# A change to a kernel

A Trainium2 kernel in raw Bass. Each change is traced through the code before it is run; then its result is given, and at the end why.

## The inputs

The reference program's inputs, by name, type and shape:

~~~text
L0_attn_hidden_states: float32 [4, 256, 256]
L0_attn_position_ids: int32 [4, 256]
L0_attn_q_w: float32 [256, 256]
L0_attn_k_w: float32 [256, 256]
L0_attn_v_w: float32 [256, 256]
L0_attn_o_w: float32 [256, 256]
L0_attn_W1: float32 [32, 8, 8]
L0_attn_b1: float32 [32, 1, 8]
L0_attn_ttt_norm_weight: float32 [32, 8]
L0_attn_ttt_norm_bias: float32 [32, 8]
L0_attn_ttt_lr_weight: float32 [32, 1, 256]
L0_attn_ttt_lr_bias: float32 [32, 1]
L0_attn_learnable_token_idx: float32 [16]
L0_attn_post_norm_weight: float32 [256]
L0_attn_post_norm_bias: float32 [256]
L0_ffn_router_gate: float32 [8, 256]
L0_ffn_expert_gate_up: float32 [8, 256, 256]
L0_ffn_expert_down: float32 [8, 128, 256]
~~~

## The kernel

This version passes the check below. Parts that the changes do not touch are left out, as marked.

~~~python
import concourse.bass as bass
from concourse import mybir
from contextlib import ExitStack
F32 = mybir.dt.float32
U32 = mybir.dt.uint32
ALU = mybir.AluOpType
ACT = mybir.ActivationFunctionType
AX = mybir.AxisListType
P = 128
B, L, HS = 4, 256, 256
NH, HD, K = 32, 8, 16
NG = 8
GT = L // NG
KC = HS // P
HH = P // HD
C1 = HD + 1
NE, NI = 8, 128
NF = 2 * B
NS = NF * NE // 2
SLOTS = [0, 3, 5, 5, 5, 5, 5, 4]
SMALL_WIDTHS = dict(ident=P, gam_row=HS, w0=C1 * HD, gam=HD, bet=HD, lrb=1, lti=K, inv=K, bet_row=HS, iota=NE, bmask=4,
                    cmask=4, mask_tok=GT, mask_last=GT, post_w=KC, post_b=KC, sel=P)
SMALL, SMALL_N = {}, 0
# ... lines 24 to 26 left out
EARLY_N = SMALL["bet_row"][0]
EPS, EPS_IN = 1e-6, 1e-5
F32R = mybir.dt.float32r
TOP = 0xFFFFF000
BR = P + 1
RT = NH + NE
def build(nc, x_bt_d, small_d, wkv_d, wq_d, wlrt_d, gup_d, down_d, wo_d, out_d):
    wblk_d = nc.dram_tensor("w_blocks", [B * KC * BR, P], F32, kind="Internal")
    with ExitStack() as ctx:
        def sb(name, shape, dt=F32):
            return ctx.enter_context(nc.sbuf_tensor(name, shape, dt))
        def sem(name):
            return ctx.enter_context(nc.semaphore(name))
        bank = [ctx.enter_context(nc.psum_tensor(f"bank{i}", [P, 512], F32)) for i in range(8)]
# ... lines 41 to 50 left out
        def part(name):
            a, n = SMALL[name]
            return small[:, a:a + n]
        ident, bmask, cmask, mask_tok, mask_last, iota, inv, lti = (
            part(k) for k in ("ident", "bmask", "cmask", "mask_tok", "mask_last", "iota", "inv", "lti"))
# ... lines 56 to 83 left out
        KP = sb("KP", [P, 2, C1, GT])
        KT = sb("KT", [P, 2, GT, C1])
        QP = sb("QP", [P, 2, GT, HD])
# ... lines 87 to 92 left out
        T = sb("T", [P, 5, HD * K])
        S = sb("S", [P, 3, K])
# ... lines 95 to 99 left out
        W = bank[3][:, P:P + HD * C1]
# ... lines 101 to 106 left out
        A = sb("A", [P, 2, 4, KC * B * GT])
# ... lines 108 to 119 left out
        G = sb("G", [P, NF, HS])
        pe_warm = sb("pe_warm", [P, 256])
        warm = sb("warm", [P, 2 * NG + 2])
        xqb = sb("xqb", [P, 2, B, HS])
        zc = x_bt[:, :, :].rearrange("p (u b) c -> p u (b c)", u=2)
        yn = xn[:, :, :].rearrange("p (u b) c -> p u b c", u=2)
        biasr = xn[0:4, :, :].rearrange("p (u b) c -> p u (b c)", u=2)
        x_tok = xkT[:, :, :, :].rearrange("p k j t -> p (k j t)").rearrange("p (f c) -> p f c", c=HS)
        zsq = wkv[:, :, :, :].rearrange("p w k c -> p w (k c)")
        zg = sb("zg", [P, 2, 512])
        zv = sb("zv", [P, 2, 64])
        zs = sb("zs", [P, 2, 64])
        zr = sb("zr", [P, 2, 64])
        o = zg
        ostat = sb("ostat", [P, B, 6])
        omv = sb("omv", [P, B, 2])
# ... lines 136 to 138 left out
        def flat(a):
            return a.rearrange("p a b c -> p (a b c)") if len(a.shape) == 4 else a.rearrange("p a b -> p (a b)")
        sgpad_flat = sgpad[:, :, :, :, :].rearrange("p r h b d -> p (r h b d)")
        gup = (sgpad_flat, flat(G[:, :, :]))
        tops = (flat(x_bt[:, :, :]), flat(A[:, :, :, :]), xn_top[:, :])
        splits = [(gup[0], flat(gup_hi[:, 0]), flat(gup_lo[:, 0])), (gup[1], flat(gup_hi[:, 1]), flat(gup_lo[:, 1])),
                  (flat(xnT[:, :, :, :]), flat(xn_hi[:, :, :, :]), flat(xn_lo[:, :, :, :]))]
        names = """keys0 warm x_0 x_a x_b small small2 wkv wq wlrt gup0 gup1 down wo xt
            dve0 pool0 var std rin xn0 xn xnT xnTc kch kchc qch qchc eta etaT sig wt
            pair0k pair0 pair0T rows rowsc xqb rmax onehot gap s12 wx tok kts
            zero_w zero_d top hi split queries pair pair_done targets sc scored mask masked chain vrc rstd sg w wrow w_saved w_loaded b_saved
            sgT sgp z0 z zc gu gact h hTp hT y g
            zg zv zs zr orow post0 ov os yn yTp yTa yTv o res fin out"""
        S_ = {n: sem("s_" + n) for n in names.split()}
        ROWS = slice(0, P)
        block = ctx.enter_context(nc.Block())
        def f_bank(f):
            return (2, 6, 4, 5, 3, 7, 0, 1)[f]
        @block.sync
        def _(sp):
            sp.dma_start(x_bt[0:P // 2, 0, :], x_bt_d[0:P // 2, 0, :]).then_inc(S_["x_0"], 16)
            sp.dma_start(small[:, 0:EARLY_N], small_d[:, 0:EARLY_N]).then_inc(S_["small"], 16)
            sp.dma_start(x_bt[:, 1:4, :], x_bt_d[:, 1:4, :]).then_inc(S_["x_a"], 16)
            sp.dma_start(x_bt[:, 4:8, :], x_bt_d[:, 4:8, :]).then_inc(S_["x_b"], 16)
            sp.dma_start(wq[:, :, :], wq_d).then_inc(S_["wq"], 16)
            for k in range(KC):
                sp.dma_start(gup[k], gup_d[:, k]).then_inc(S_[f"gup{k}"], 16)
            sp.wait_ge(S_["zero_w"], 1)
            sp.dma_start(bass.AP(wblk_d, 0, [[P, P], [BR * P, B * KC], [1, P]]), wblk[:, 0, :, :]).then_inc(S_["zero_d"], 16)
            sp.dma_start(down[:, :, :], down_d).then_inc(S_["down"], 16)
            sp.dma_start(wo[:, :, :], wo_d).then_inc(S_["wo"], 16)
            sp.wait_ge(S_["zero_d"], 16)
            def save_w(j):
                sp.wait_ge(S_["wrow"], j + 1)
                if j:
                    sp.wait_ge(S_["w_loaded"], 16 * j)
                sp.dma_start(bass.AP(wblk_d, 0, [[HD * P + HD, P], [P, HD], [1, HD]]),
                             wrow[:, 0:HD * HD].rearrange("p (c d) -> p c d", d=HD)).then_inc(S_["w_saved"], 16)
            def load_w(j):
                sp.wait_ge(S_["w_saved"], 16 * (j + 1))
                if j >= 2:
                    sp.wait_ge(S_["z0"], j - 1)
                sp.dma_start(wblk[:, j % 2, :, :],
                             bass.AP(wblk_d, 0, [[P, P], [BR * P, B * KC], [1, P]])).then_inc(S_["w_loaded"], 16)
            def save_b(j):
                if j:
                    sp.wait_ge(S_["b_saved"], 64 * j)
                else:
                    sp.wait_ge(S_["xnT"], 5)
                for b in range(B):
                    sp.dma_start(biasr[j % 4:j % 4 + 1, j // 4, :].rearrange("p (h b d) -> p b h d", b=B, d=HD)[:, b],
                                 wrow[b * NH:b * NH + NH, HD * HD:]).then_inc(S_["b_saved"], 16)
            save_w(0)
            load_w(0)
            save_b(0)
            for j in range(NG):
                if j + 1 < NG:
                    save_w(j + 1)
                if j + 1 < NG:
                    load_w(j + 1)
                if j + 1 < NG:
                    save_b(j + 1)
                if j == 7:
                    sp.wait_ge(S_["sc"], 4 * NG)
                    sp.dma_start(x_tok[:, :, :], x_bt_d).then_inc(S_["xt"], 16)
            for f in range(0, NF, 2):
                sp.wait_ge(S_["fin"], f + 2)
                sp.dma_start(out_d[:, f:f + 2, :], G[:, f:f + 2, :]).then_inc(S_["out"], 16)
            sp.wait_ge(S_["out"], 16 * NF // 2)
        @block.gpsimd
        def _(pool):
            mask_bc = mask[:, :].unsqueeze(1).broadcast_to([P, KC * B, GT])
            def mask_scores(j, i):
                pool.wait_ge(S_["scored"], 4 * j + i)
                scores = A[:, j % 2, i - 1, :].rearrange("p (h t) -> p h t", t=GT)
                pool.tensor_tensor(scores, scores, mask_bc, ALU.mult).then_inc(S_["masked"], 1)
# ... lines 215 to 218 left out
            n = [2]
            def link(ins):
                n[0] += 1
                ins.then_inc(S_["pool0"], 1)
                pool.wait_ge(S_["pool0"], n[0])
            def centre(full, tree, m):
                v = full.rearrange("p (m d) -> p m d", d=HD)
                t4 = tree.rearrange("p (m d) -> p m d", d=4)
                link(pool.tensor_tensor(t4, v[:, :, 0:4], v[:, :, 4:8], ALU.add))
                link(pool.tensor_tensor(t4[:, :, 0:2], t4[:, :, 0:2], t4[:, :, 2:4], ALU.add))
                link(pool.tensor_tensor(t4[:, :, 0:1], t4[:, :, 0:1], t4[:, :, 1:2], ALU.add))
                link(pool.tensor_scalar(t4[:, :, 0:1], t4[:, :, 0:1], -1.0 / HD, 0.0, ALU.mult, ALU.add))
                return pool.tensor_tensor(v, v, t4[:, :, 0:1].broadcast_to([P, m, HD]), ALU.add)
# ... lines 232 to 234 left out
            def normalise_input(first, end, count):
                pool.wait_ge(S_["rin"], count)
                for j in range(first, end):
                    pool.tensor_scalar(xn[:, j, :], x_bt[:, j, :], mv[:, j, 0:1], rstd_in[:, j:j + 1],
                                       ALU.subtract, ALU.mult).then_inc(S_["xn"], 1)
            def bias_targets(j):
                pool.wait_ge(S_["pair_done"] if j else S_["pair0T"], j or 1)
                if j:
                    pool.tensor_copy(KT[:, j % 2, :, 0:HD], KP[:, j % 2, 0:HD, :].rearrange("p c t -> p t c")).then_inc(S_["kts"], 1)
                q = QP[:, j % 2, :, :]
                pool.tensor_tensor(q, q, gb[:, :].unsqueeze(1).broadcast_to([P, GT, HD]), ALU.add).then_inc(S_["targets"], 1)
            def masked_queries(j):
                pool.wait_ge(S_["qchc"], 2 + 2 * (j // 4))
                if j >= 2:
                    pool.wait_ge(S_["sc"], 4 * (j - 1))
                for h in range(4):
                    pool.tensor_scalar(xqm[:, j % 2, :, :, h, :], xqT[:, :, :, GT * j:GT * j + GT],
                                       cmask[:, h:h + 1], 0.0, ALU.mult, ALU.add).then_inc(S_["queries"], 1)
            def hidden_product(i):
                pool.wait_ge(S_["gact"], 3 * (i + 1))
                if i >= 2:
                    pool.wait_ge(S_["hTp"], i - 1)
                pool.tensor_tensor(hh[:, i % 2, :, :], gate[:, i % 2, :, :], upw[:, i % 2, :, :],
                                   ALU.mult).then_inc(S_["h"], 1)
            def half_scale(u):
                for k in range(2):
                    pool.wait_ge(S_["zc"], 4 * u + 4)
                    if u:
                        pool.wait_ge(S_["yn"], 2 * (k + 1))
                    pool.tensor_tensor(zg[:, k, :].rearrange("p (b c) -> p b c", c=HS),
                                       zc[:, u, 512 * k:512 * k + 512].rearrange("p (b c) -> p b c", c=HS),
                                       gam_row.unsqueeze(1).broadcast_to([P, 2, HS]), ALU.mult).then_inc(S_["zg"], 1)
            def pad_grads(j):
                pool.wait_ge(S_["sgT"], j + 1)
                if j >= 2:
                    pool.wait_ge(S_["z"], 2 * (j - 1))
                for hf in range(KC):
                    heads = slice(HH * hf, HH * hf + HH)
                    pool.tensor_tensor(sgpad[:, j % 2, heads, :, :],
                                       sgT[:, :].rearrange("p (h d) -> p h d", d=HD)[:, heads].unsqueeze(2)
                                       .broadcast_to([P, HH, B, HD]),
                                       bmask.unsqueeze(1).unsqueeze(3).broadcast_to([P, HH, B, HD]),
                                       ALU.mult).then_inc(S_["sgp"], 1)
            def residual(f):
                pool.wait_ge(S_["yn"], 2 * B)
                pool.wait_ge(S_["res"], f + 1)
                pool.tensor_tensor(G[:, f, :], G[:, f, :], x_tok[:, f, :], ALU.add).then_inc(S_["fin"], 1)
            def lower_half(n):
                full, hi, lo = splits[n]
                pool.wait_ge(S_["hi"], n + 1)
                pool.tensor_tensor(lo.bitcast(F32R), full, hi, ALU.subtract).then_inc(S_["split"], 1)
            def lower_tiles(first, end):
                pool.wait_ge(S_["hi"], 3)
                pool.tensor_tensor(xn_lo[:, :, first:end, :].bitcast(F32R), xnT[:, :, first:end, :], xn_hi[:, :, first:end, :],
                                   ALU.subtract).then_inc(S_["split"], 1)
            def score_masks():
                pool.wait_ge(S_["tok"], 1)
                link(pool.tensor_scalar(mask2[:, :], mask_last, tok[:, K - 1:K], 0.0, ALU.mult, ALU.add))
                link(pool.tensor_tensor(mask[:, :].rearrange("p (m t) -> p m t", t=K),
                                        mask_tok.rearrange("p (m t) -> p m t", t=K),
                                        tok[:, :].unsqueeze(1).broadcast_to([P, 2, K]), ALU.mult))
                link(pool.tensor_tensor(mask[:, :], mask[:, :], mask2[:, :], ALU.add))
            def routes():
                pool.wait_ge(S_["rmax"], 1)
                pool.tensor_tensor(gap[:, :], mx[:, :, 0], mx[:, :, 1], ALU.subtract).then_inc(S_["gap"], 1)
            def route_weights():
                pool.wait_ge(S_["onehot"], 2)
                pool.wait_ge(S_["s12"], 2)
                for k in range(2):
                    link(pool.tensor_tensor(oh[:, k, :, :], oh[:, k, :, :],
                                            s12[:, k, :].unsqueeze(2).broadcast_to([P, NF, NE]), ALU.mult))
                pool.tensor_tensor(wexp[:, :, :], oh[:, 0, :, :], oh[:, 1, :, :], ALU.add).then_inc(S_["wx"], 1)
            bias_targets(0)
            normalise_input(1, 4, 2)
            normalise_input(4, 8, 3)
            bias_targets(1)
            pool.wait_ge(S_["small2"], 16)
            score_masks()
            lower_half(0)
            lower_half(1)
            masked_queries(0)
            lower_tiles(0, 2)
            routes()
            masked_queries(1)
            route_weights()
            lower_tiles(2, NG)
            for i in range(1, 5):
                mask_scores(0, i)
            def query_bias(n):
                pool.wait_ge(S_["rowsc"], 4)
                for i in range(n, n + 2):
                    rows = xqb[:, i // B, i % B, :]
                    pool.tensor_tensor(rows, rows, bet_row, ALU.add).then_inc(S_["xqb"], 1)
            def first_half_rows():
                for k in range(2):
                    pool.wait_ge(S_["zr"], k + 1)
                    pool.wait_ge(S_["zg"], k + 1)
                    rows = o[:, k, :].rearrange("p (a d) -> p a d", d=HD)
                    link(pool.tensor_tensor(rows, rows, zr[:, k, :].unsqueeze(2).broadcast_to([P, 64, HD]), ALU.mult))
                    pool.wait_ge(S_["xqb"], 2 * B)
                    pool.tensor_tensor(o[:, k, :], o[:, k, :],
                                       xqb[:, 0, 2 * k:2 * k + 2, :].rearrange("p b c -> p (b c)"), ALU.add).then_inc(S_["orow"], 1)
            slot = 0
            for j in range(1, NG):
                slots = list(range(slot, slot + SLOTS[j]))
                slot += SLOTS[j]
                if j == 1:
                    hidden_product(slots.pop(0))
                    pad_grads(0)
                else:
                    pad_grads(j - 1)
                    hidden_product(slots.pop(0))
                mask_scores(j, 1)
                if j > 1:
                    mask_scores(j, 2)
                    hidden_product(slots.pop(0))
                else:
                    hidden_product(slots.pop(0))
                    mask_scores(j, 2)
                mask_scores(j, 3)
                hidden_product(slots.pop(0))
                mask_scores(j, 4)
                if j + 1 < NG:
                    masked_queries(j + 1)
                    bias_targets(j + 1)
                if 1 < j < 6:
                    query_bias(2 * (j - 2))
                if j == 5:
                    half_scale(0)
                for i in slots:
                    hidden_product(i)
                if j == 6:
                    first_half_rows()
            pad_grads(NG - 1)
            half_scale(1)
            pool.wait_ge(S_["xt"], 16)
            for f in range(NF):
                residual(f)
        @block.scalar
        def _(act):
# ... lines 375 to 378 left out
            def input_std(n, first, end):
                act.wait_ge(S_["var"], n + 1)
                if n == 0:
                    act.wait_ge(S_["dve0"], 3)
                act.activation(std_in[:, first:end], mv[:, first:end, 1], ACT.Sqrt,
                               bias=eps_in[:, 0:1]).then_inc(S_["std"], 1)
            def xn_out0():
                act.wait_ge(S_["xnT"], 1)
                act.copy(xnT[:, :, 0, :], bank[4][:, 0:KC * P].rearrange("p (k t) -> p k t", k=KC)).then_inc(S_["xnTc"], 1)
            def xn_out(banks, count, first, end):
                for k in range(KC):
                    act.wait_ge(S_["xnT"], count + k)
                    act.copy(xnT[:, k, first:end, :].rearrange("p j t -> p (j t)"),
                             bank[banks[k]][:, 0:P * (end - first)]).then_inc(S_["xnTc"], 1)
            def keys_out(n, banks, first, end):
                for hf in range(KC):
                    act.wait_ge(S_["kch"], 2 * n + hf + 1)
                    act.copy(xkT[:, hf, first:end, :].rearrange("p j t -> p (j t)"),
                             bank[banks[hf]][:, P * (first % 4):P * (first % 4) + P * (end - first)]).then_inc(S_["kchc"], 1)
            def queries_out(u):
                for hf in range(KC):
                    act.wait_ge(S_["qch"], 2 * u + hf + 1)
                    act.copy(xqT[:, hf, :, P * u:P * u + P].rearrange("p b (j t) -> p j b t", t=GT),
                             bank[hf][:, :].rearrange("p (j b t) -> p j b t", j=4, b=B)).then_inc(S_["qchc"], 1)
            def rates(n, first, end):
                act.wait_ge(S_["etaT"], n + 1)
                if n == 0:
                    act.wait_ge(S_["small"], 16)
                act.activation(sig[:, GT * first:GT * end], eta[:, GT * first:GT * end], ACT.Sigmoid,
                               bias=lrb).then_inc(S_["sig"], 1)
            def query_rows(u):
                for i in range(2 * u, 2 * u + 2):
                    act.wait_ge(S_["rows"], i + 1)
                    act.copy(xqb[:, u, :, P * (i % 2):P * (i % 2) + P],
                             bank[4 + 2 * (i % 2)][:, :].rearrange("p (b c) -> p b c", b=B)).then_inc(S_["rowsc"], 1)
            def high_half(n):
                act.wait_ge(S_["top"], n + 1)
                act.copy(splits[n][1].bitcast(F32R), tops[n]).then_inc(S_["hi"], 1)
            def scores_out(j, i):
                act.wait_ge(S_["sc"], 4 * j + i)
                act.activation(A[:, j % 2, i - 1, :], bank[2][:, 0:256], ACT.Identity,
                               bias=one[:, 0:1]).then_inc(S_["scored"], 1)
            def step_std(n):
                act.wait_ge(S_["vrc"], n + 1)
                act.activation(sv[:, 0, :], sxx[:, :], ACT.Sqrt, bias=eps[:, 0:1], scale=1.0 / HD).then_inc(S_["rstd"], 1)
                act.activation(sv[:, 1, :], sxx[:, :], ACT.Identity, bias=eps[:, 0:1], scale=1.0 / HD).then_inc(S_["rstd"], 1)
            def expert_slot(i):
                f, e = divmod(i, 4)
                if i < NS:
                    bk = bank[4 + i % 2][:, :].rearrange("p (e g i) -> p e g i", e=2, g=2)
                    act.wait_ge(S_["gu"], i + 1)
                    if i >= 2:
                        act.wait_ge(S_["h"], i - 1)
                    act.activation(gate[:, i % 2, :, :], bk[:, :, 0, :], ACT.Silu).then_inc(S_["gact"], 1)
                    for r in range(2):
                        act.activation(upw[:, i % 2, r, :], bk[:, r, 1, :], ACT.Copy,
                                       scale=wexp[:, f, 2 * e + r:2 * e + r + 1]).then_inc(S_["gact"], 1)
                if 1 <= i <= NS:
                    act.wait_ge(S_["hTp"], i)
                    if i >= 3:
                        act.wait_ge(S_["y"], i - 2)
                    act.copy(hT[:, (i - 1) % 2, :, :].rearrange("p e t -> p (e t)"), bank[6][:, 0:2 * P]).then_inc(S_["hT"], 1)
                if i >= 5 and e == 1:
                    act.wait_ge(S_["y"], i - 1)
                    act.activation(G[:, f - 1, :], bank[7][:, 0:HS], ACT.Silu).then_inc(S_["g"], 1)
            def preload_sqrt(n):
                act.activation(warm[:, n:n + 1], eps[:, :], ACT.Sqrt)
            def half_out(u):
                if u:
                    act.wait_ge(S_["zv"], 2)
                views = (zsq.rearrange("p w (k h d) -> p (w k) h d", k=2, d=HD),
                         x_bt[:, 4 * u:4 * u + 4, :].rearrange("p b (h d) -> p b h d", d=HD))
                for view, func in zip(views, (ACT.Square, ACT.Copy)):
                    for k in range(2):
                        if func == ACT.Square:
                            act.wait_ge(S_["z"], 8 * u + 6 + k + 1)
                        act.activation(view[:, :, HH * k:HH * k + HH, :].rearrange("p b h d -> p h b d"),
                                       bank[k][:, :].rearrange("p (h b d) -> p h b d", b=B, d=HD), func
                                       ).then_inc(S_["zc"], 1)
            def norm_z(u):
                for k in range(2):
                    act.wait_ge(S_["zv"], 2 * u + k + 1)
                    act.activation(zs[:, k, :], zv[:, k, :], ACT.Sqrt, bias=eps[:, 0:1], scale=1.0 / HD).then_inc(S_["zs"], 1)
            def norm_o(u):
                for k in range(2):
                    act.wait_ge(S_["ov"], 2 * u + k + 1)
                    act.activation(osd[:, 2 * k:2 * k + 2], omv[:, 2 * k:2 * k + 2, 1], ACT.Sqrt,
                                   bias=eps[:, 0:1]).then_inc(S_["os"], 1)
            def post_rows(f):
                act.wait_ge(S_["yTp"], f + 1)
                for k in range(KC):
                    act.activation(yT[:, f // B, k, :, f % B, :],
                                   bank[f_bank(f)][:, P * k:P * k + P].rearrange("p (j t) -> p j t", t=GT), ACT.Identity,
                                   scale=post_w[:, k:k + 1], bias=post_b[:, k:k + 1]).then_inc(S_["yTa"], 1)
            input_std(0, 0, 1)
            xn_out0()
            rates(0, 0, 1)
            preload_sqrt(0)
            input_std(1, 1, 4)
            step_std(0)
            input_std(2, 4, 8)
            xn_out((2, 4), 2, 1, 4)
# ... lines 481 to 486 left out
            rates(1, 1, NG)
            preload_sqrt(1)
            high_half(2)
            query_rows(0)
# ... lines 491 to 505 left out
            for j in range(1, NG):
# ... lines 507 to 509 left out
                if j == 1:
                    scores_out(1, 1)
                    expert_slot(slots.pop(0))
                    scores_out(1, 2)
                else:
                    preload_sqrt(2 * j)
                    scores_out(j, 1)
                    step_std(2 * j)
                    scores_out(j, 2)
                    if j == 4:
                        half_out(0)
                    if j == 6:
                        norm_z(0)
                    if j == 7:
                        norm_o(0)
# ... lines 525 to 528 left out
                    scores_out(j, 4)
                if j > 1:
                    preload_sqrt(2 * j + 1)
                    step_std(2 * j + 1)
                if j == 4:
                    scores_out(j, 4)
                for i in slots:
                    expert_slot(i)
            act.wait_ge(S_["small2"], 16)
            expert_slot(NS)
            expert_slot(NS + 1)
            preload_sqrt(0)
            half_out(1)
            norm_z(1)
            norm_o(1)
            post_rows(4)
            post_rows(5)
        @block.vector
        def _(v):
            n0 = [0]
            def link(ins, semaphore=S_["dve0"], count=n0):
                count[0] += 1
                ins.then_inc(semaphore, 1)
                v.wait_ge(semaphore, count[0])
            link(v.memset(eps_in[:, :], EPS_IN))
            link(v.memset(eps[:, :], EPS))
            link(v.memset(one[:, :], 1.0))
            def input_stats(sem_name, first, end):
                v.wait_ge(S_[sem_name], 16 if first else 32)
                for j in range(first, end):
                    ins = v.bn_stats(stats[:, j, :], x_bt[:, j, :])
                link(ins)
                for j in range(first, end):
                    ins = v.bn_aggr(mv[:, j, :], stats[:, j, :])
                ins.then_inc(S_["var"], 1)
            def input_rstd(n, first, end):
                v.wait_ge(S_["std"], n + 1)
                v.reciprocal(rstd_in[:, first:end], std_in[:, first:end]).then_inc(S_["rin"], 1)
# ... lines 567 to 586 left out
            def token_rates():
                link(v.tensor_tensor(tok[:, :], inv, lti, ALU.add))
                link(v.tensor_scalar(tok[:, :], tok[:, :], 0.0, None, ALU.max))
                v.tensor_scalar(ntok[:, :], tok[:, K - 1:K], -1.0 / HD, None, ALU.mult).then_inc(S_["tok"], 1)
                v.wait_ge(S_["tok"], 1)
            rows_out = bank[7][:, 0:NG * RT].rearrange("p (j e) -> p j e", e=RT)
            def rates_to_pairs(n, first, end):
                v.wait_ge(S_["eta"], n + 1)
                v.transpose(eta[:, GT * first:GT * end].rearrange("p (j t) -> p j t", t=GT),
                            rows_out[:, first:end, 0:NH]).then_inc(S_["etaT"], 1)
            def keys_by_token(ring, rows):
                return v.transpose(KT[:, ring, :, 0:HD].rearrange("p t c -> p c t"), rows.rearrange("p (h c) -> p c h", c=HD))
            def keys_by_channel(ring, rows):
                return v.transpose(KP[:, ring, 0:HD, :], rows.rearrange("p (h c) -> p c h", c=HD))
            def targets_by_token(ring, rows):
                return v.transpose(QP[:, ring, :, :].rearrange("p t c -> p c t"), rows.rearrange("p (h c) -> p c h", c=HD))
            def group_to_pairs(ring, bk):
                keys_by_channel(ring, bk[:, 0:256])
                return targets_by_token(ring, bk[:, 256:512])
            def route_choices():
# ... lines 607 to 619 left out
                for k in range(2):
                    v.tensor_tensor(oh[:, k, :, :], iota.unsqueeze(1).broadcast_to([P, NF, NE]),
                                    mif[:, :, k:k + 1].broadcast_to([P, NF, NE]), ALU.is_equal).then_inc(S_["onehot"], 1)
            OPS = 17
            def minibatch(j, ring, m, fill, last=False):
# ... lines 625 to 705 left out
            def upper_half(n):
                if n < 2:
                    v.wait_ge(S_[f"gup{n}"], 16)
                else:
                    v.wait_ge(S_["xnTc"], 5)
                if n == 0:
                    v.wait_ge(S_["xn"], 7)
                full = splits[n][0]
                v.tensor_scalar(tops[n].bitcast(U32), full.bitcast(U32), TOP, None, ALU.bitwise_and).then_inc(S_["top"], 1)
            def group(j, ring, fills=lambda m, i: None, last=False):
                def next_pairs(i):
                    if i == 0 and not last:
                        v.wait_ge(S_["pair"], j + 1)
                        first = isinstance(j, int) and j == 1
                        group_to_pairs(1 - ring, bank[5 if first else 2]).then_inc(S_["pair_done"], 1)
                    fills(0, i)
                minibatch(j, ring, 0, next_pairs)
                minibatch(j, ring, 1, lambda i: fills(1, i), last)
                gradients_out(j)
            def gradients_out(j):
                if not isinstance(j, int) or j:
                    v.wait_ge(S_["sgp"], 2 * j)
                v.transpose(sgT[:, :].rearrange("p (h d) -> p d h", d=HD),
                            sgb[:, :, :].rearrange("p d t -> p (d t)")).then_inc(S_["sgT"], 1)
            def half_variance(u):
                for k in range(2):
                    v.wait_ge(S_["zc"], 4 * u + 2)
                    v.tensor_reduce(zv[:, k, :], zsq[:, k, :].rearrange("p (a d) -> p a d", d=HD), AX.X,
                                    ALU.add).then_inc(S_["zv"], 1)
            def first_half_factors():
                for k in range(2):
                    v.wait_ge(S_["zs"], k + 1)
                    v.reciprocal(zr[:, k, :], zs[:, k, :]).then_inc(S_["zr"], 1)
            def row_stats(k):
                for b in range(2):
                    ins = v.bn_stats(ostat[:, 2 * k + b, :], o[:, k, HS * b:HS * b + HS])
                link(ins, S_["post0"], post_count)
                for b in range(2):
                    ins = v.bn_aggr(omv[:, 2 * k + b, :], ostat[:, 2 * k + b, :])
                ins.then_inc(S_["ov"], 1)
            def first_half_stats():
                for k in range(2):
                    v.wait_ge(S_["orow"], k + 1)
                    row_stats(k)
            def second_half_rows(k):
                p0 = post_count
                v.wait_ge(S_["zs"], 3 + k)
                link(v.reciprocal(zr[:, k, :], zs[:, k, :]), S_["post0"], p0)
                v.wait_ge(S_["zg"], 3 + k)
                link(v.tensor_tensor(o[:, k, :].rearrange("p (a d) -> p a d", d=HD),
                                     zg[:, k, :].rearrange("p (a d) -> p a d", d=HD),
                                     zr[:, k, :].unsqueeze(2).broadcast_to([P, 64, HD]), ALU.mult), S_["post0"], p0)
                link(v.tensor_tensor(o[:, k, :], o[:, k, :],
                                     xqb[:, 1, 2 * k:2 * k + 2, :].rearrange("p b c -> p (b c)"), ALU.add), S_["post0"], p0)
                row_stats(k)
            def post_rows(f):
                v.wait_ge(S_["yTp"], f + 1)
                for k in range(KC):
                    v.tensor_scalar(yT[:, f // B, k, :, f % B, :],
                                    bank[f_bank(f)][:, P * k:P * k + P].rearrange("p (j t) -> p j t", t=GT),
                                    post_w[:, k:k + 1], post_b[:, k:k + 1], ALU.mult, ALU.add).then_inc(S_["yTv"], 1)
            def half_normalise(u, k):
                v.wait_ge(S_["os"], 2 * u + k + 1)
                link(v.reciprocal(ors[:, 2 * k:2 * k + 2], osd[:, 2 * k:2 * k + 2]), S_["post0"], post_count)
                for b in range(2):
                    i = 2 * k + b
                    v.tensor_scalar(yn[:, u, i, :], o[:, k, HS * b:HS * b + HS], omv[:, i, 0:1], ors[:, i:i + 1],
                                    ALU.subtract, ALU.mult).then_inc(S_["yn"], 1)
            def gate_rows(first, end):
                for f in range(first, end):
                    v.wait_ge(S_["o"], f + 1)
                    v.wait_ge(S_["g"], f + 1)
                    v.tensor_tensor(G[:, f, :], bank[f_bank(f)][:, 256:512], G[:, f, :], ALU.mult).then_inc(S_["res"], 1)
            post_count = [0]
            def first_fills(i):
# ... lines 781 to 792 left out
            def second_fills(i):
                if i == 0:
                    v.wait_ge(S_["pair"], 1)
                    group_to_pairs(1, bank[6]).then_inc(S_["pair_done"], 1)
                elif i == 1:
                    upper_half(0)
                    upper_half(1)
                    upper_half(2)
                else:
                    rates_to_pairs(1, 1, NG)
# ... lines 803 to 810 left out
            def routes_and_rates(m, i):
                if (m, i) == (0, 1):
                    route_choices()
                    v.wait_ge(S_["sig"], 2)
# ... lines 815 to 818 left out
            def first_half_a(m, i):
                if (m, i) == (0, 1):
                    half_variance(0)
                if (m, i) == (1, 1):
                    first_half_factors()
            def first_half_b(m, i):
                if (m, i) == (0, 1):
                    first_half_stats()
                if (m, i) == (1, 1):
                    half_normalise(0, 0)
                    half_normalise(0, 1)
            group(6, 0, first_half_a)
            group(7, 1, first_half_b, last=True)
            v.wait_ge(S_["small2"], 16)
            for f in range(4):
                post_rows(f)
            half_variance(1)
            gate_rows(0, 2)
            second_half_rows(0)
            second_half_rows(1)
            half_normalise(1, 0)
            half_normalise(1, 1)
            post_rows(6)
            post_rows(7)
            gate_rows(2, NF)
        @block.tensor
        def _(pe):
            pe.wait_ge(S_["warm"], 1)
            for _ in range(7):
                pe.matmul(bank[2][:, 0:256], pe_warm[:, 0:P], pe_warm[:, :], start=True, stop=True)
            pe.wait_ge(S_["small"], 16)
            def xn_channels(banks, first, end):
                for k in range(KC):
                    for j in range(first, end):
                        pe.wait_ge(S_["xn"], j)
                        ins = pe.transpose(bank[banks[k]][:, P * (j - first):P * (j - first) + P], xn[:, j, P * k:P * k + P], ident)
                    ins.then_inc(S_["xnT"], 1)
            def channels(w, banks, u, name, first=0, end=4):
                for hf in range(KC):
                    for k in range(KC):
                        ins = pe.matmul(bank[banks[hf]][:, P * first:P * end], w[:, k, P * hf:P * hf + P],
                                        xnT[:, k, 4 * u + first:4 * u + end, :].rearrange("p j t -> p (j t)"),
                                        start=(k == 0), stop=(k == KC - 1))
                    ins.then_inc(S_[name], 1)
            def rates(first, end):
                for j in range(first, end):
                    for k in range(KC):
                        ins = pe.matmul(bank[7][:, RT * j:RT * j + RT], xnT[:, k, j, :], wlrt[:, k, :],
                                        start=(k == 0), stop=(k == KC - 1))
                ins.then_inc(S_["eta"], 1)
            def pair_rows(j, bk):
                for hf in range(KC):
                    pe.transpose(bk[:, P * hf:P * hf + P], xkT[:, hf, j, :], ident)
                return target_rows(j, bk[:, 256:512])
            def target_rows(j, rows):
                for k in range(KC):
                    ins = pe.matmul(rows, xnT[:, k, j, :], wt[:, k, :], start=(k == 0), stop=(k == KC - 1))
                return ins
            def key_rows(j, rows):
                for k in range(KC):
                    ins = pe.matmul(rows, xnT[:, k, j, :], wk[:, k, :], start=(k == 0), stop=(k == KC - 1))
                return ins
            def tile(j, i):
                bk = bank[2]
                if i == 1 and 1 < j < NG - 1:
                    pe.wait_ge(S_["pair_done"], j + 1)
                elif i == 1 and j == 0:
                    pe.wait_ge(S_["xnTc"], 5)
                else:
                    pe.wait_ge(S_["scored"], 4 * j + max(i - 1, 0))
                if i == 0:
                    pair_rows(j + 1, bk).then_inc(S_["pair"], 1)
                else:
                    q = i - 1
                    pe.wait_ge(S_["queries"], 4 * (j + 1))
                    for hf in range(KC):
                        for b in range(B):
                            ins = pe.matmul(bk[32 * b:32 * b + 32, P * hf:P * hf + P],
                                            xkT[32 * q:32 * q + 32, hf, j, GT * b:GT * b + GT],
                                            xqm[32 * q:32 * q + 32, j % 2, hf, b, :, :].rearrange("p h t -> p (h t)"),
                                            start=True, stop=True)
                    ins.then_inc(S_["sc"], 1)
            def query_rows(u):
                pe.wait_ge(S_["qchc"], 2 * (u + 1))
                if u:
                    pe.wait_ge(S_["rowsc"], 2)
                else:
                    pe.wait_ge(S_["xnTc"], 5)
                    pe.wait_ge(S_["pair_done"], 1)
                for hf in range(KC):
                    for b in range(B):
                        ins = pe.transpose(bank[4 + 2 * hf][:, P * b:P * b + P], xqT[:, hf, b, P * u:P * u + P], ident)
                    ins.then_inc(S_["rows"], 1)
            def expert_slot(i):
                if i < NS:
                    f, e = divmod(i, 4)
                    if i >= 2:
                        pe.wait_ge(S_["gact"], 3 * (i - 1))
                    else:
                        pe.wait_ge(S_["rowsc"], 4)
                        pe.wait_ge(S_["pair_done"], 2)
                        pe.wait_ge(S_["split"], 3)
                        pe.wait_ge(S_["hi"], 3)
                    if i == 8:
                        pe.wait_ge(S_["split"], 4)
                    terms = [(x, w, k) for k in range(KC) for x, w in ((xn_hi, gup_hi), (xn_hi, gup_lo), (xn_lo, gup_hi))]
                    for n, (x, w, k) in enumerate(terms):
                        ins = pe.matmul(bank[4 + i % 2][:, :], x[:, k, f, :].bitcast(F32R),
                                        w[:, k, 2 * e:2 * e + 2, :].rearrange("p e i -> p (e i)").bitcast(F32R),
                                        start=(n == 0), stop=(n == len(terms) - 1))
                    ins.then_inc(S_["gu"], 1)
                if 1 <= i <= NS:
                    pe.wait_ge(S_["h"], i)
                    if i >= 2:
                        pe.wait_ge(S_["hT"], i - 1)
                    for r in range(2):
                        ins = pe.transpose(bank[6][:, P * r:P * r + P], hh[:, (i - 1) % 2, r, :], ident)
                    ins.then_inc(S_["hTp"], 1)
                if i >= 2:
                    f, e = divmod(i - 2, 4)
                    pe.wait_ge(S_["hT"], i - 1)
                    if i == 2:
                        pe.wait_ge(S_["wx"], 1)
                        pe.wait_ge(S_["down"], 16)
                    if e == 0 and f:
                        pe.wait_ge(S_["g"], f)
                    for r in range(2):
                        ins = pe.matmul(bank[7][:, 0:HS], hT[:, i % 2, r, :], down[:, 2 * e + r, :],
                                        start=(e == 0 and r == 0), stop=(e == 3 and r == 1))
                    ins.then_inc(S_["y"], 1)
            def group_start(j):
                pe.wait_ge(S_["w_loaded"], 16 * (j + 1))
                if j == 0:
                    pe.wait_ge(S_["qchc"], 4)
                if j == 4:
                    pe.wait_ge(S_["zc"], 4)
                rows_j = slice(32 * (j % 4), 32 * (j % 4) + 32)
                for hf in range(KC):
                    for b in range(B):
                        ins = pe.matmul(bank[hf][rows_j, :].rearrange("p (h b d) -> p h b d", b=B, d=HD)[:, :, b, :],
                                        xqT[:, hf, b, GT * j:GT * j + GT], wblk[:, j % 2, KC * b + hf, :],
                                        start=(b == 0), stop=False, skip_group_check=True)
                ins.then_inc(S_["z0"], 1)
            def group_end(j):
                pe.wait_ge(S_["masked"], 4 * (j + 1))
                rows_j = slice(32 * (j % 4), 32 * (j % 4) + 32)
                for h in range(NH):
                    hf, r = divmod(h, HH)
                    q, c = r // 4, GT * (4 * hf + r % 4)
                    if r == 0:
                        pe.wait_ge(S_["sgp"], 2 * j + hf + 1)
                    ins = pe.matmul(bank[hf][rows_j, 4 * HD * r:4 * HD * r + 4 * HD], A[:, j % 2, q, c:c + GT],
                                    sgpad[:, j % 2, h, :, :].rearrange("p b d -> p (b d)"),
                                    start=False, stop=(j % 4 == 3 and r == HH - 1), skip_group_check=True)
                    if r == HH - 1:
                        ins.then_inc(S_["z"], 1)
            def half_bias(u):
                pe.wait_ge(S_["small2"], 16)
                pe.wait_ge(S_["b_saved"], 256 * (u + 1))
                for k in range(2):
                    pe.matmul(bank[k][:, :], sel, biasr[:, u, 512 * k:512 * k + 512],
                              start=False, stop=False, skip_group_check=True)
            def post_channels(f):
                pe.wait_ge(S_["yn"], f + 1)
                if f == 4:
                    pe.wait_ge(S_["sgT"], NG)
                if f == 5:
                    pe.wait_ge(S_["g"], NF)
                for k in range(KC):
                    ins = pe.transpose(bank[f_bank(f)][:, P * k:P * k + P], yn[:, f // 4, f % 4, P * k:P * k + P], ident)
                ins.then_inc(S_["yTp"], 1)
            def project(f):
                if f < B:
                    pe.wait_ge(S_["yTv"], 8)
                else:
                    pe.wait_ge(S_["yTa"], 4)
                    pe.wait_ge(S_["yTv"], 12)
                for k in range(KC):
                    ins = pe.matmul(bank[f_bank(f)][:, 256:512], yT[:, f // B, k, f % B].rearrange("p b t -> p (b t)"), wo[:, k, :],
                                    start=(k == 0), stop=(k == KC - 1))
                ins.then_inc(S_["o"], 1)
            pe.wait_ge(S_["xn0"], 1)
            for k in range(KC):
                ins = pe.transpose(bank[4][:, P * k:P * k + P], xn[:, 0, P * k:P * k + P], ident)
            ins.then_inc(S_["xnT"], 1)
            pe.wait_ge(S_["wkv"], 16)
# ... lines 1005 to 1032 left out
                tile(0, i)
            slot = 0
            for j in range(1, NG):
                slots = list(range(slot, slot + SLOTS[j]))
                slot += SLOTS[j]
                expert_slot(slots.pop(0))
                tile(j, 1)
                if j == 1:
                    expert_slot(slots.pop(0))
                if j == 4:
                    half_bias(0)
                group_end(j - 1)
                tile(j, 2)
                if j > 1:
                    expert_slot(slots.pop(0))
                tile(j, 3)
                expert_slot(slots.pop(0))
                tile(j, 4)
                group_start(j)
                if j + 2 < NG:
                    tile(j + 1, 0)
                for i in slots:
                    expert_slot(i)
            half_bias(1)
            expert_slot(NS)
            expert_slot(NS + 1)
            pe.wait_ge(S_["wo"], 16)
            pe.wait_ge(S_["gact"], 3 * NS)
            pe.wait_ge(S_["hT"], NS)
            for f in range(4):
                post_channels(f)
            group_end(NG - 1)
            for f in range(4):
                project(f)
            def zero_products(count):
                for _ in range(count):
                    pe.matmul(bank[1][:, 0:256], pe_warm[:, 0:P], pe_warm[:, :], start=True, stop=True)
            pe.wait_ge(S_["zc"], 8)
            zero_products(8)
            pe.wait_ge(S_["ov"], 3)
            zero_products(10)
            pe.wait_ge(S_["ov"], 4)
            zero_products(5)
            for f in range(4, NF):
                post_channels(f)
            for f in range(4, NF):
                project(f)
def kernel(**inputs):
    import numpy as np
    import concourse.bacc as bacc
    from concourse.bass_utils import run_bass_kernel_spmd
    a = {k: np.ascontiguousarray(w) for k, w in inputs.items()}
    def in_major(w):
        return w.T.reshape(KC, P, -1).transpose(1, 0, 2)
    def rep(w):
        return np.broadcast_to(w.reshape(1, -1), (P, w.size))
    def pairs(w):
        return np.broadcast_to(w.reshape(1, NH, -1), (B, NH, w.size // NH)).reshape(P, -1)
    x = a["L0_attn_hidden_states"]
    gu = a["L0_ffn_expert_gate_up"].reshape(NE, KC, P, NI, 2).transpose(2, 1, 0, 4, 3).reshape(P, KC, NE, 2 * NI)
# ... lines 1093 to 1117 left out
    aps = [nc.dram_tensor(k, w.shape, F32, kind="ExternalInput").ap() for k, w in arrays.items()]
    out = nc.dram_tensor("out", (P, NF, HS), F32, kind="ExternalOutput").ap()
# ... lines 1120 to 1123 left out
~~~

## The check

Each version is built for the chip and then run in the instruction-level simulator with its race detector on. The run must end, and the outputs must be finite and agree with the reference within bounds. A version can fail by a data race, a semaphore race, a deadlock, NaN or inf, wrong values, a read of memory that it has not written, or a refusal by the build. The simulator fills memory that was never written with NaN and refuses most reads of bytes that still belong to an earlier tile.

## Change 1, to the kernel above

~~~diff
--- before.py
+++ after.py
@@ -148,12 +148,16 @@
             pair0k pair0 pair0T rows rowsc xqb rmax onehot gap s12 wx tok kts
             zero_w zero_d top hi split queries pair pair_done targets sc scored mask masked chain vrc rstd sg w wrow w_saved w_loaded b_saved
             sgT sgp z0 z zc gu gact h hTp hT y g
-            zg zv zs zr orow post0 ov os yn yTp yTa yTv o res fin out"""
+            zg zv zs zr orow post0 osum ov os yn yTp yTa yTv o res fin out"""
         S_ = {n: sem("s_" + n) for n in names.split()}
         ROWS = slice(0, P)
         block = ctx.enter_context(nc.Block())
         def f_bank(f):
             return (2, 6, 4, 5, 3, 7, 0, 1)[f]
+        def y_rows(f, k):
+            if f < 4:
+                return bank[2][:, 256 * (f % 2) + P * k:256 * (f % 2) + P * k + P]
+            return bank[f_bank(f)][:, P * k:P * k + P]
         @block.sync
         def _(sp):
             sp.dma_start(x_bt[0:P // 2, 0, :], x_bt_d[0:P // 2, 0, :]).then_inc(S_["x_0"], 16)
@@ -276,7 +280,10 @@
                                        bmask.unsqueeze(1).unsqueeze(3).broadcast_to([P, HH, B, HD]),
                                        ALU.mult).then_inc(S_["sgp"], 1)
             def residual(f):
-                pool.wait_ge(S_["yn"], 2 * B)
+                if f < 2:
+                    pool.wait_ge(S_["osum"], f + 1)
+                else:
+                    pool.wait_ge(S_["yn"], 2 * B)
                 pool.wait_ge(S_["res"], f + 1)
                 pool.tensor_tensor(G[:, f, :], G[:, f, :], x_tok[:, f, :], ALU.add).then_inc(S_["fin"], 1)
             def lower_half(n):
@@ -318,6 +325,7 @@
             masked_queries(1)
             route_weights()
             lower_tiles(2, NG)
+            bias_targets(2)
             for i in range(1, 5):
                 mask_scores(0, i)
             def query_bias(n):
@@ -356,7 +364,8 @@
                 mask_scores(j, 4)
                 if j + 1 < NG:
                     masked_queries(j + 1)
-                    bias_targets(j + 1)
+                    if j > 1:
+                        bias_targets(j + 1)
                 if 1 < j < 6:
                     query_bias(2 * (j - 2))
                 if j == 5:
@@ -468,7 +477,7 @@
                 act.wait_ge(S_["yTp"], f + 1)
                 for k in range(KC):
                     act.activation(yT[:, f // B, k, :, f % B, :],
-                                   bank[f_bank(f)][:, P * k:P * k + P].rearrange("p (j t) -> p j t", t=GT), ACT.Identity,
+                                   y_rows(f, k).rearrange("p (j t) -> p j t", t=GT), ACT.Identity,
                                    scale=post_w[:, k:k + 1], bias=post_b[:, k:k + 1]).then_inc(S_["yTa"], 1)
             input_std(0, 0, 1)
             xn_out0()
@@ -535,11 +544,12 @@
                 for i in slots:
                     expert_slot(i)
             act.wait_ge(S_["small2"], 16)
+            preload_sqrt(0)
+            half_out(1)
             expert_slot(NS)
+            norm_z(1)
             expert_slot(NS + 1)
             preload_sqrt(0)
-            half_out(1)
-            norm_z(1)
             norm_o(1)
             post_rows(4)
             post_rows(5)
@@ -755,14 +765,15 @@
                 link(v.tensor_tensor(o[:, k, :].rearrange("p (a d) -> p a d", d=HD),
                                      zg[:, k, :].rearrange("p (a d) -> p a d", d=HD),
                                      zr[:, k, :].unsqueeze(2).broadcast_to([P, 64, HD]), ALU.mult), S_["post0"], p0)
-                link(v.tensor_tensor(o[:, k, :], o[:, k, :],
-                                     xqb[:, 1, 2 * k:2 * k + 2, :].rearrange("p b c -> p (b c)"), ALU.add), S_["post0"], p0)
+                v.tensor_tensor(o[:, k, :], o[:, k, :],
+                                xqb[:, 1, 2 * k:2 * k + 2, :].rearrange("p b c -> p (b c)"), ALU.add).then_inc(S_["osum"], 1)
+                v.wait_ge(S_["osum"], k + 1)
                 row_stats(k)
             def post_rows(f):
                 v.wait_ge(S_["yTp"], f + 1)
                 for k in range(KC):
                     v.tensor_scalar(yT[:, f // B, k, :, f % B, :],
-                                    bank[f_bank(f)][:, P * k:P * k + P].rearrange("p (j t) -> p j t", t=GT),
+                                    y_rows(f, k).rearrange("p (j t) -> p j t", t=GT),
                                     post_w[:, k:k + 1], post_b[:, k:k + 1], ALU.mult, ALU.add).then_inc(S_["yTv"], 1)
             def half_normalise(u, k):
                 v.wait_ge(S_["os"], 2 * u + k + 1)
@@ -830,17 +841,20 @@
             group(6, 0, first_half_a)
             group(7, 1, first_half_b, last=True)
             v.wait_ge(S_["small2"], 16)
-            for f in range(4):
-                post_rows(f)
+            post_rows(0)
+            post_rows(1)
             half_variance(1)
+            post_rows(2)
+            post_rows(3)
+            second_half_rows(0)
             gate_rows(0, 2)
-            second_half_rows(0)
             second_half_rows(1)
             half_normalise(1, 0)
             half_normalise(1, 1)
+            gate_rows(2, 4)
             post_rows(6)
             post_rows(7)
-            gate_rows(2, NF)
+            gate_rows(4, NF)
         @block.tensor
         def _(pe):
             pe.wait_ge(S_["warm"], 1)
@@ -980,12 +994,16 @@
                               start=False, stop=False, skip_group_check=True)
             def post_channels(f):
                 pe.wait_ge(S_["yn"], f + 1)
+                if f == 0:
+                    pe.wait_ge(S_["scored"], 4 * NG)
+                if f == 2:
+                    pe.wait_ge(S_["yTv"], 4)
                 if f == 4:
                     pe.wait_ge(S_["sgT"], NG)
                 if f == 5:
                     pe.wait_ge(S_["g"], NF)
                 for k in range(KC):
-                    ins = pe.transpose(bank[f_bank(f)][:, P * k:P * k + P], yn[:, f // 4, f % 4, P * k:P * k + P], ident)
+                    ins = pe.transpose(y_rows(f, k), yn[:, f // 4, f % 4, P * k:P * k + P], ident)
                 ins.then_inc(S_["yTp"], 1)
             def project(f):
                 if f < B:
@@ -1039,8 +1057,6 @@
                 tile(j, 1)
                 if j == 1:
                     expert_slot(slots.pop(0))
-                if j == 4:
-                    half_bias(0)
                 group_end(j - 1)
                 tile(j, 2)
                 if j > 1:
@@ -1051,28 +1067,31 @@
                 group_start(j)
                 if j + 2 < NG:
                     tile(j + 1, 0)
+                if j == NG - 1:
+                    post_channels(0)
+                    post_channels(1)
                 for i in slots:
                     expert_slot(i)
-            half_bias(1)
+                if j % 4 == 3:
+                    half_bias(j // 4)
+            group_end(NG - 1)
+            post_channels(2)
+            post_channels(3)
             expert_slot(NS)
             expert_slot(NS + 1)
             pe.wait_ge(S_["wo"], 16)
             pe.wait_ge(S_["gact"], 3 * NS)
             pe.wait_ge(S_["hT"], NS)
             for f in range(4):
-                post_channels(f)
-            group_end(NG - 1)
-            for f in range(4):
                 project(f)
             def zero_products(count):
                 for _ in range(count):
                     pe.matmul(bank[1][:, 0:256], pe_warm[:, 0:P], pe_warm[:, :], start=True, stop=True)
             pe.wait_ge(S_["zc"], 8)
-            zero_products(8)
             pe.wait_ge(S_["ov"], 3)
-            zero_products(10)
+            zero_products(4)
             pe.wait_ge(S_["ov"], 4)
-            zero_products(5)
+            zero_products(1)
             for f in range(4, NF):
                 post_channels(f)
             for f in range(4, NF):
~~~

### Trace

1. The hunks, in order.
 - Names: adds semaphore `osum`.
 - `y_rows(f, k)`: f < 4 maps to bank 2, columns 256·(f%2)+128k; f ≥ 4 keeps `f_bank(f)`.
 - Pool `residual`: for f = 0, 1 the wait moves from `yn` 8 to `osum` f+1.
 - Pool: `bias_targets(2)` moves from trip j = 1 to before `mask_scores(0, i)`; it touches KT, KP, QP ring 0.
 - Act: `post_rows` reads `y_rows`; the tail runs `half_out(1)`, slot 32, `norm_z(1)`, slot 33.
 - Vector: the third link of `second_half_rows` becomes `osum`; `post_rows` reads `y_rows`; the tail is reordered.
 - PE: `post_channels` gains waits on `scored` 32 and `yTv` 4; `half_bias(0)` moves to the end of j = 3 and `half_bias(1)` to the end of j = 7; `post_channels(0..1)` enter j = 7; `group_end(7)` and `post_channels(2..3)` precede slot 32; there are fewer zero products.

2. Pool `bias_targets(2)`. It waits for `pair_done` 2. Count 1 comes from `second_fills`, count 2 from `next_pairs(0)` of group 1, which needs `pair` 2. Could that need `masked`, now delayed? The only printed `masked` wait is in `group_end(j)`, first reached on PE in trip j = 1 after `tile(1, 1)`. Vector's `sgp` wait for group 1 is in `gradients_out(1)`, after `pair_done` 2. The targets and `kts` for group 1 come from `bias_targets(1)`, still earlier on Pool. No printed cycle exists; `minibatch` is partly left out. The guard on ring 0 is the same `pair_done` 2, and Vector issues `group_to_pairs(0, ...)` only after group 0 has used that ring. The `if j > 1` guard keeps groups 3 to 7 at one call each, so `targets` and `kts` keep their order.

3. `half_bias(0)` at the end of j = 3. It waits `b_saved` 256, produced by `save_b(3)` in sync trip j = 2. That needs `w_saved`, `w_loaded` and `z0` 2, all available before PE's `group_start(3)` passes its own `w_loaded` 64. Are the written bits right? `group_start(3)` has already run with `start=(b == 0)`, so the fourth quadrant of banks 0 and 1 is open, and the bias is added with `start=False`. `group_end(3)` follows in trip 4 with `z` 7 and 8. The Trainium skill's TensorE page says matmuls complete in program order, so `z` covers the bias. The addends are merely reordered.

4. `half_bias(1)` waits `b_saved` 512, from `save_b(7)` in sync trip 6. It runs after `group_start(7)` and before `group_end(7)`. `biasr` shares `xn` with `yn`: half 0 of `yn` is written after `zc` 2, hence after `half_bias(0)`; half 1 is written after `z` 16, hence after `half_bias(1)`. Both overwrites are ordered.

5. `post_channels(0)` and `(1)` in trip 7: can PE starve its producers? Slots are 28 to 31. PE has issued 28, 29, 30, `tile(7, 4)` and `group_start(7)`; only slot 31 lies behind. `yn` 1 and 2 come from `half_normalise(0, 0)` in group 7's fill (1, 1). It waits `os` from `norm_o(0)`, which Act runs after `scores_out(7, 2)`; `ov` comes from fill (0, 1), and `orow` from Pool at the end of j = 6, whose slots reach 27. Vector's second minibatch needs `step_std(15)`, behind `scores_out(7, 4)`; its `sc` 32 comes from `tile(7, 4)`, already issued. Act's slot loop, which holds slot 31, stands after that. Lines 525 to 528 are left out, so the exact pops there are unseen. No printed line makes `yn` or `scored` 32 need PE slot 31.

6. Bank 2 before the new writes: its last old reader is `scores_out(7, 4)`, and `if f == 0: pe.wait_ge(S_["scored"], 4 * NG)` closes that. f = 0 uses columns 0 to 255, f = 1 columns 256 to 511. Reuse by f = 2 and 3 waits `yTv` 4, two rows of two increments each. `project(0)` overwrites columns 256 to 511 after `yTv` 8, so after `post_rows(3)`. Bytes are safe throughout.

7. Bank collision, not bytes: can PE write f = 1 while Vector reads f = 0? There is no semaphore between them. `yTp` 1 lets `post_rows(0)` start, and `post_channels(1)` waits only `yn` 2. Vector, however, raises `yn` 2 before `half_normalise(0, 1)`, the rest of minibatch 1 and `gradients_out(7)`, and only then reaches `post_rows(0)`. PE therefore normally finishes long before; a PE late at `group_start(7)` would be exposed.
 The same question for f = 3 against `post_rows(2)`: PE issues the four transposes right after `group_end(7)` once `yTv` is 4. Vector first runs `half_variance(1)`, which waits `zc` 6, that is two Act squares over 512 columns behind `z` 15 and 16, then two reductions. The PSUM page forbids simultaneous access to a bank and quadrant, disjoint columns included; here the accesses are separated by work rather than by a semaphore. This is a possible fault, not a certain one.

8. The wait cycle at the tail. Act: `half_out(1)` needs `z` 16. PE's `group_end(7)` needs `masked` 32 and `sgp` 16; Pool's `pad_grads(7)` follows `hidden_product(31)`, which needs `gact` 96 from Act slot 31, inside Act's loop. `sgT` 8 comes from Vector group 7. PE `post_channels(2)` needs `yTv` 4; Vector's `post_rows(0)` and `(1)` need only `yTp` 1 and 2. PE slot 32 needs `h` 32 and `hT` 31. Act slot 32 needs `hTp` 32 and `y` 30. `norm_z(1)` needs `zv` 4, from `half_variance(1)` behind `zc` 6. PE slot 33 needs `hT` 32; Act slot 33 needs `y` 32. Each count comes from an earlier step of this list.

9. Vector tail. `second_half_rows(0)` needs `zs` 3 and `zg` 3, the latter from Pool after `zc` 8 and `yn` 2. `gate_rows(0, 2)` needs `o` 1 and 2; `project(0)` needs `yTv` 8, issued before. PE projects all four before waiting on `ov` 3, so no loop forms. `gate_rows(2, 4)` reads banks 4 and 5 while PE uses 3, 7, 0 and 1. Those are free: `sgT` 8, `g` 8, `zc` 8.
 Projection banks 6, 4 and 5 are released by `hT` 32 and `gact` 96. `project(4)` needs `yTa` 4 and `yTv` 12, and Vector supplies counts 9 to 12 after `gate_rows(2, 4)`, whose `o` 3 and 4 already exist.

10. `osum` and the removed link. The add raises `osum`, Vector waits k+1, then `bn_stats` reads `o`. The VectorE page names such a semaphore as a cure for a same-engine read after write. `link` increments `post_count` only with its own instructions, so its counts stay exact.
 `residual(0)` needs no `yn` value: it touches `G` and `x_tok`, guarded by `res` and `xt`. `osum` 2 follows from `second_half_rows(1)`, which does not wait for `fin`.

11. Early write of `yT`. `post_rows(0)` now writes it before the experts end. The declaration of `yT` is left out, so an alias cannot be tested. No printed name shares it.

12. Weighing. No wait cycle, byte overlap, wrong count or unordered value is found. The riskiest new access is the pair of row blocks sharing bank 2: reuse is closed by `yTv` 4 and `yTv` 8, and the neighbouring-half accesses are kept apart by the work between them. A bank conflict is the most likely fault if one exists, with the unseen `yT` storage behind it. The forecast is a pass.

Verdict before the run: it passes the check (chance of passing: 77 in 100).

### Result

The version failed with a data race.

~~~text
PsumBankConflict: PSUM bank conflict (core 0): DVE READ(bank2) and the earlier PE WRITE(bank2) both use PSUM bank 2, partitions 0-31, and nothing orders them: the earlier instruction is PE instruction #957 and engine DVE is only synchronized with PE instructions through #955.
Prior Instruction I-3269 :  PE Matmult out=[dt.float32@bank2_set+384:[[512, 128], [1, 128]]] in=[dt.float32@small_set:[[973, 128], [1, 128]], dt.float32@xn_set+384:[[2048, 128], [1, 128]]] start_tensor_calc=True stop_tensor_calc=True is_transpose=True tile_size=(128, 128) tile_position=(0, 0)  update:S[s_yTp]++1
Current Instruction I-1957 : DVE TensorScalarPtr wait:S[s_yTp]>=1 out=[dt.float32@xqm_set:[[2048, 128], [128, 4], [1, 32]]] in=[dt.float32@bank2_set:[[512, 128], [1, 128]], dt.float32@small_set+841:[[973, 128], [1, 1]], dt.float32@small_set+843:[[973, 128], [1, 1]]] op0=AluOpType.mult reverse0=False op1=AluOpType.add reverse1=False apply_transpose=False is_tensor_scalar_addr=False is_scalar_tensor_tensor=False is_tensor_tensor_scan=False negate_second_output=False  update:S[s_yTv]++1
~~~

## Trying a fix

Step 7 found both neighbouring-half conflicts. PE #957 is the second transpose of `post_channels(1)`, at bank 2 column 384; Vector's `post_rows(0)` waits only `yTp` 1, reaching #955. Each pair's reads need both rows' transposes counted: 2, then 4, which also covers `post_rows(2)`.

~~~diff
--- before.py
+++ after.py
@@ -771,5 +771,5 @@
                 row_stats(k)
             def post_rows(f):
-                v.wait_ge(S_["yTp"], f + 1)
+                v.wait_ge(S_["yTp"], f // 2 * 2 + 2 if f < 4 else f + 1)
                 for k in range(KC):
                     v.tensor_scalar(yT[:, f // B, k, :, f % B, :],
~~~

Counts 2 and 4 put both transposed rows of a pair before Vector's first read of bank 2; `yTv` 4 and 8 already guard the next writes. No cycle follows: `yn` 4 precedes `post_rows(0)`, and `post_channels(3)` needs nothing from `post_rows(2)`. Rows 6 and 7 keep their separate banks and counts. The remaining risk is a later fault in the reordered tail that this stop hid. Chance of passing: 87 in 100.

The patched version passed the check.

The run confirms that waiting for 2 and then 4 of `yTp` supplies the missing order, and that no later fault was hidden; the patched version was not run on a chip. The patch cures the fault. It gives up only Vector's reading row 0 or 2 before PE has transposed the next row; one shared bank forbids that read during those transposes anyway. The shared-bank layout and the reordered tail stay.

## Why change 1 failed

The deciding rule is on the Trainium skill's PSUM page: guard by bank × quadrant, not by address. Before the change, `f_bank` gave these four rows banks 2, 6, 4 and 5, so a wait for each row's own transposes was enough. That page says a real overlap raises `PSUM_COLLISION` and can give wrong reads, so a chip is exposed too; the Vector work in between makes an overlap less likely.

The trace in hindsight. Step 7 reached the exact pair, said "There is no semaphore between them", and then let it go with "PE therefore normally finishes long before". It rightly saw work and no semaphore between the accesses, yet called this "a possible fault, not a certain one". For the check the fault is certain, because nothing in that work waits on PE's second row. The check asks for order, and the PSUM rule cited in the same step covers disjoint columns.

Step 12's "No wait cycle, byte overlap, wrong count or unordered value is found" therefore leaves out a conflict that step 7 had already shown, and its "kept apart by the work between them" is no ordering. Step 7's second pair, f = 3 against `post_rows(2)`, has the same gap, which the patched version closes as well.

Step 3's "The addends are merely reordered" is wrong, though harmless: in both versions `half_bias(0)` stands between `group_start(3)` and `group_end(3)`, so the order of the additions in banks 0 and 1 does not change.

Step 11 left the storage of `yT` open. The message places it in `xqm_set`, so that step's "No printed name shares it" is wrong, since `xqm` is printed; the wait for `scored` 32 before `post_channels(0)` puts `post_rows` after the last printed reads of `xqm`.

To carry over. When a change packs rows from separate PSUM banks into one, check that every read by one engine and every write by another in the same bank and quadrant are ordered by a semaphore, one way or the other, even when their columns differ. Work lying between the two accesses does not order them.
